# A change to a kernel

A Trainium2 kernel in raw Bass. Each change is traced through the code before it is run; then its result is given, and at the end why.

## The inputs

From the reference program:

~~~python
kernel_name = 'mk_decoder_postln_d1_seqx_r4_7f9eba'
~~~

The reference program's inputs, by name, type and shape:

~~~text
x: float32 [32, 112, 256]
ctx_1024: float32 [32, 375, 256]
mask_BxSxS2_ff0: float32 [32, 112, 375]
L0_attn_norm1_w: float32 [256]
L0_attn_in_proj_w: float32 [1064, 256]
L0_attn_conv_w: float32 [544, 1, 4]
L0_attn_conv_b: float32 [544]
L0_attn_A_param: float32 [8, 16]
L0_attn_dt_bias: float32 [8]
L0_attn_D_skip: float32 [8]
L0_attn_out_proj_w: float32 [256, 512]
L0_attn_out_proj_b: float32 [256]
L0_attn_norm2_w: float32 [256]
L0_attn_fc1_w: float32 [1024, 256]
L0_attn_fc1_b: float32 [1024]
L0_attn_fc2_w: float32 [256, 1024]
L0_attn_fc2_b: float32 [256]
L0_xattn_ln_g: float32 [256]
L0_xattn_ln_b: float32 [256]
L0_xattn_cln_g: float32 [256]
L0_xattn_cln_b: float32 [256]
L0_xattn_Wq: float32 [256, 1024]
L0_xattn_Wkv: float32 [256, 128]
L0_xattn_Wout: float32 [1024, 256]
L0_xattn_W1: float32 [256, 2048]
L0_xattn_W2: float32 [1024, 256]
L0_ffn_w1: float32 [1024, 256]
L0_ffn_b1: float32 [1024]
L0_ffn_w2: float32 [256, 1024]
L0_ffn_b2: float32 [256]
~~~

## The kernel

This version passes the check below. Parts that the changes do not touch are left out, as marked.

~~~python
from contextlib import ExitStack
import numpy as np
import concourse.bass as bass
from concourse import mybir
FP32 = mybir.dt.float32
INT32 = mybir.dt.int32
FP16 = mybir.dt.float16
FP8 = mybir.dt.float8e4
ALU = mybir.AluOpType
ACT = mybir.ActivationFunctionType
B, S, D = 32, 112, 256
J = 375
GB = 4
NG = B // GB
T = GB * S
KD = D // 128
DIN, HM, NS, PH = 512, 8, 16, 64
KI = DIN // 128
NT = 3 + 2 * KI
TAPS = 4
Q = 16
NQ = S // Q
HALF = Q // 2
HID = 4 * D
KH = HID // 128
HA, DH = 16, 64
KA = HA * DH // 128
JT, JP = 3, 125
MAGIC = float(0x5F3759DF)
RMS_EPS, LN_EPS, BC_EPS = 1e-6, 1e-5, 1e-6
# ... lines 31 to 33 left out
    def __init__(self, sem, per, first=0, apart=None):
        self.sem, self.per, self.first, self.apart = sem, per, first, apart
    def value(self, i, k):
        return i * self.per + (k + self.first)
def hold(eng, count, i, k=0, apart=None):
    v = count.value(i, k)
    if isinstance(v, int) and v <= 0:
        return
    eng.wait_ge(count.sem, v)
    if apart is not None:
        eng.sem_inc(apart, 1)
RSQRT = 10
def rsqrt(dve, v, y, t, done, i, k):
    dve.tensor_scalar(y.bitcast(INT32), v.bitcast(INT32), -0.5, MAGIC, ALU.mult, ALU.add).then_inc(done.sem, 1)
    for step in range(3):
        hold(dve, done, i, k + 3 * step + 1)
        dve.tensor_tensor(t, y, y, ALU.mult).then_inc(done.sem, 1)
        hold(dve, done, i, k + 3 * step + 2)
        dve.scalar_tensor_tensor(out=t, in0=t, scalar=-0.5, in1=v, op0=ALU.mult, op1=ALU.mult).then_inc(done.sem, 1)
        hold(dve, done, i, k + 3 * step + 3)
        dve.scalar_tensor_tensor(out=y, in0=t, scalar=1.5, in1=y, op0=ALU.add, op1=ALU.mult).then_inc(done.sem, 1)
    hold(dve, done, i, k + RSQRT)
    return k + RSQRT
LN = 3 * GB + 1 + RSQRT
# ... lines 58 to 72 left out
def mixer(nc, ctx0, apart, X, ident, x_in, i_in, x_dram, w):
    ctx = ExitStack()
    with ctx:
        def sb(name, shape, dt=FP32):
            return ctx.enter_context(nc.sbuf_tensor(name, shape, dt))
        def count(name, per, first=0):
            return Count(ctx0.enter_context(nc.semaphore(name)), per, first, apart)
# ... lines 80 to 95 left out
        th = sb("m_th", [128, 2, T])
# ... lines 97 to 125 left out
        PS = ctx.enter_context(nc.psum_tensor("m_ps", [128, 8, 512], FP32))
# ... lines 127 to 140 left out
        a_th = count("a_th", 2 + 2 * KI)
        a_si = count("a_si", 2 + 2 * KI)
# ... lines 143 to 160 left out
        b_x1 = count("b_x1", 2 * 2)
        b_sq = count("b_sq", GB)
        b_nv = count("b_nv", 1 + RSQRT + GB)
        b_xt = count("b_xt", 1, 1)
        b_hn = count("b_hn", KD)
        b_f1 = count("b_f1", KH)
        b_gl = count("b_gl", KH, 1)
        b_f2 = count("b_f2", GB)
        b_r = count("b_r", 2 * 2)
        b_s = count("b_s", 2, 1)
        b_ln = count("b_ln", LN)
        block = ctx.enter_context(nc.Block())
        def bank(n):
            return PS[:, n, :]
        def blk(ap, l0, l1, step=1):
            return ap.rearrange("p c (k l) -> p c k l", l=Q)[:, :, :, l0:l1:step]
        @block.sync
        def _(sp):
            sp.dma_start(ident[:, :], w["ident"]).then_inc(i_in, 16)
            for dst, src in ((w_in[:, :, :], w["w_in"]), (cols[:, 0:33], w["cols"]), (cw[:, :, :], w["cw"]), (zg[0:S, 0:2, :], w["causal"])):
                sp.dma_start(dst, src).then_inc(s_w1.sem, 16)
            for dst, src in ((w_out[:, :, :], w["w_out"]), (bo[:, :], w["bo"]), (fc1[:, :, :], w["fc1"]), (fc2[:, :, :], w["fc2"]), (bf2[:, :], w["bf2"])):
                sp.dma_start(dst, src).then_inc(s_w2.sem, 16)
            with sp.Fori(1, NG) as i:
                hold(sp, x_in, i)
                sp.dma_start(X[:, bass.ds(i * GB, GB), :], x_dram[bass.ds(i * GB, GB), :, :].rearrange("b s d -> s b d")).then_inc(x_in.sem, 16)
        @block.tensor
        def _(pe):
            def turn_tokens(i):
                hold(pe, a_nv, i, 1 + RSQRT + GB)
                hold(pe, b_s, i - 1)
                for k in range(KD):
                    for b in range(GB):
                        last = pe.transpose(bank(6 + k)[:, b * S:(b + 1) * S], xs[:, b, k * 128:(k + 1) * 128], ident[0:S, 0:S])
                last.then_inc(a_xt.sem, 1)
            def in_tile(n, to):
                for k in range(KD):
                    last = pe.matmul(to, w_in[:, k, n * 128:(n + 1) * 128], xn[:, k, :], start=(k == 0), stop=(k == KD - 1))
                last.then_inc(a_proj.sem, 1)
            def dt_tile(i):
                hold(pe, a_xn, i, KD)
                in_tile(0, bank(6)[:, 0:T])
            def stage_a(i):
                hold(pe, b_mc, i)
                hold(pe, b_yt, i)
                for n in range(1, NT):
                    if n >= 5:
                        done, k = ((a_cv, 3), (a_cv, 6), (a_si, 3), (a_si, 4), (a_si, 5), (a_si, 6))[n - 5]
                        hold(pe, done, i, k)
                    in_tile(n, bank(n % 4)[:, 0:T])
                    if n == 6:
                        hold(pe, a_bsq, i, 2)
                        for c in range(2):
                            for b in range(GB):
                                last = pe.matmul(bank(5)[0:S, c * GB + b:c * GB + b + 1], th[:, c, b * S:(b + 1) * S], head0,
                                                 start=True, stop=True)
                        last.then_inc(a_bst.sem, 1)
                    if n == 9:
                        hold(pe, a_rr, i, 1 + RSQRT)
                        for c in range(2):
                            for b in range(GB):
                                last = pe.matmul(bank(4 + c)[:, b * S:(b + 1) * S], rr[:, c * GB + b:c * GB + b + 1].to_broadcast([S, 128]),
                                                 ident[0:S, 0:S], start=True, stop=True)
                            last.then_inc(a_bb.sem, 1)
            def turn_u(i):
                hold(pe, a_si, i, 2 + 2 * KI)
                for b in range(GB):
                    if b >= 2:
                        hold(pe, a_uTc, i, b - 1)
                    for k in range(KI):
                        last = pe.transpose(bank(b % 2)[0:S, k * 128:(k + 1) * 128], ua[:, k, b * S:(b + 1) * S], ident[:, :])
                    last.then_inc(a_uT.sem, 1)
            def stage_b1(i, more=True):
                hold(pe, a_Lm, i, 2 * HM)
                hold(pe, a_R, i, a_R.per)
                hold(pe, b_gl, i)
                hold(pe, a_uTc, i, GB)
                def scan_out(b):
                    hold(pe, b_mc, i, 2 * b + 2)
                    if b >= 2:
                        hold(pe, b_yt, i, KI * (b - 1))
                    for h in range(HM):
                        last = pe.matmul(bank(4 + b % 2)[PH * (h % 2):PH * (h % 2) + PH, (h // 2) * S:(h // 2 + 1) * S],
                                         uT[:, b, h * PH:(h + 1) * PH], MTs[:, b % 2, :, h, :], start=True, stop=True)
                    last.then_inc(b_y.sem, 1)
                for b in range(GB):
                    for half, blocks in enumerate((range(0, 4), range(4, NQ))):
                        if b >= 2:
                            hold(pe, b_mc, i, 2 * (b - 2) + half + 1)
                        for j in blocks:
                            for c in range(2):
                                last = pe.matmul(bank(2 * (b % 2) + half)[0:S, (j % 4) * 128:(j % 4 + 1) * 128],
                                                 Rb[:, c, b, j * S:(j + 1) * S], Lm[:, c, b * NQ + j, :, :],
                                                 start=(c == 0), stop=(c == 1))
                        last.then_inc(b_mt.sem, 1)
                    if more and b == 3:
                        dt_tile(i + 1)
                    if b >= 1:
                        scan_out(b - 1)
                    if more and b == 2:
                        turn_tokens(i + 1)
                scan_out(GB - 1)
            def out_project(i, more=True):
                hold(pe, b_s, i)
                if more:
                    hold(pe, a_abs, i + 1, 1)
                    hold(pe, a_rl, i + 1, 1)
                for b in range(GB):
                    hold(pe, b_yg, i, b + 1)
                    for k in range(KI):
                        last = pe.matmul(bank(6 + b // 2)[0:S, (b % 2) * D:(b % 2 + 1) * D], yg[:, k, b * S:(b + 1) * S], w_out[:, k, :],
                                         start=(k == 0), stop=(k == KI - 1))
                    last.then_inc(b_op.sem, 1)
            def hidden(i, more=True):
                hold(pe, b_nv, i, 1 + RSQRT + GB)
                for k in range(KD):
                    for b in range(GB):
                        last = pe.transpose(bank(6 + k)[:, b * S:(b + 1) * S], xs[:, b, k * 128:(k + 1) * 128], ident[0:S, 0:S])
                last.then_inc(b_xt.sem, 1)
                hold(pe, b_hn, i, KD)
                for n in range(KH):
                    if n == 2:
                        if more:
                            hold(pe, a_dB, i + 1, 2)
                        else:
                            hold(pe, b_yt, i, b_yt.per)
                    if n >= 4:
                        hold(pe, b_gl, i, n - 3)
                    for k in range(KD):
                        last = pe.matmul(bank(4 + (n + 2) % 4)[:, 0:T], fc1[:, k, n * 128:(n + 1) * 128], xn[:, k, :],
                                         start=(k == 0), stop=(k == KD - 1))
                    last.then_inc(b_f1.sem, 1)
            def down(i):
                hold(pe, b_gl, i, KH)
                for b in range(GB):
                    for k in range(KH):
                        last = pe.matmul(bank(6 + b // 2)[0:S, (b % 2) * D:(b % 2 + 1) * D], gl[:, k, b * S:(b + 1) * S], fc2[:, k, :],
                                         start=(k == 0), stop=(k == KH - 1))
                    last.then_inc(b_f2.sem, 1)
            pe.sem_inc(b_xt.sem, 1)
            pe.wait_ge(i_in, 16)
            pe.wait_ge(s_w1.sem, 64)
            pe.wait_ge(s_w2.sem, 80)
            pe.wait_ge(s_prep.sem, 1)
            pe.wait_ge(s_zero.sem, 5)
            turn_tokens(0)
            dt_tile(0)
            stage_a(0)
            turn_u(0)
            with pe.Fori(0, NG - 1) as g:
                stage_b1(g)
                out_project(g)
                stage_a(g + 1)
                hidden(g)
                turn_u(g + 1)
                down(g)
            stage_b1(NG - 1, more=False)
            out_project(NG - 1, more=False)
            hidden(NG - 1, more=False)
            down(NG - 1)
        @block.scalar
        def _(act):
            def square_sums(i, src, done, dst):
                for b in range(GB):
                    if b >= 2:
                        hold(act, done, i, b - 1)
                    act.activation(th[0:S, b % 2, 0:D], src(b), ACT.Square, accum_out=dst[:, b:b + 1]).then_inc(done.sem, 1)
            def squares_a(i):
                act.wait_ge(x_in.sem, x_in.value(i, 16))
                hold(act, a_nv, i)
                square_sums(i, lambda b: X[:, bass.ds(i * GB + b, 1), :].rearrange("p o d -> p (o d)"), a_sq, st[:, 0:4])
            def normed_a(i):
                hold(act, a_xt, i, 1)
                for k in range(KD):
                    act.activation(xn[:, k, :], bank(6 + k)[:, 0:T], ACT.Copy, scale=n1w[:, k:k + 1]).then_inc(a_xn.sem, 1)
            def squares_b(i):
                hold(act, b_x1, i, 4)
                square_sums(i, lambda b: x1[:, b, :], b_sq, st[:, 4:8])
            def step_parts(i):
                hold(act, a_proj, i, 1)
                hold(act, a_Lm, i)
                act.activation(ew, bank(6)[:, 0:T], ACT.Abs, bias=dtb).then_inc(a_abs.sem, 1)
                hold(act, a_abs, i, 1)
                act.activation(ew, ew, ACT.Exp, scale=-1.0).then_inc(a_abs.sem, 1)
            def tiles_a(i, more=True):
                def tap(c, n, dst):
                    hold(act, a_proj, i, n + 1)
                    act.activation(dst, bank(n % 4)[:, 0:T], ACT.Identity, scale=cw[:, c, TAPS - 1:TAPS], bias=conv_b[:, c:c + 1]).then_inc(a_tap.sem, 1)
                def tanh_half(m, src, ready, k):
                    hold(act, ready, i, k)
                    if m >= 2:
                        hold(act, a_si, i, m - 1)
                    act.activation(th[:, m % 2, :], src, ACT.Tanh, scale=0.5).then_inc(a_th.sem, 1)
                hold(act, a_L, i)
                tap(0, 1, BCa[:, 0, :])
                tap(1, 2, BCa[:, 1, :])
                tanh_half(0, BCa[:, 0, :], a_cv, 3)
                tanh_half(1, BCa[:, 1, :], a_cv, 6)
                for c in range(2):
                    hold(act, a_si, i, c + 1)
                    act.activation(th[:, c, :], BCa[:, c, :], ACT.Square).then_inc(a_bsq.sem, 1)
                hold(act, a_bst, i, 1)
                for m in range(KI):
                    tanh_half(2 + m, bank((3 + m) % 4)[:, 0:T], a_proj, 4 + m)
                hold(act, b_yt, i)
                for m in range(KI + 1):
                    if m == 3 and more:
                        normed_b(i - 1)
                    if m < KI:
                        tap(2 + m, 3 + KI + m, ua[:, m, :])
                    if m >= 1:
                        tanh_half(2 + KI + m - 1, ua[:, m - 1, :], a_cv, 6 + 3 * m)
            def turned_u(i):
                for b in range(GB):
                    hold(act, a_uT, i, b + 1)
                    act.activation(uT[:, b, :], bank(b % 2)[0:S, :], ACT.Copy).then_inc(a_uTc.sem, 1)
            def heads(i):
                hold(act, a_L, i, 2)
                hold(act, b_mt, i)
                for c in range(2):
                    for h in range(HM):
                        act.activation(Lm[:, c, :, h, :], Lp[:, c, :].rearrange("p (k l) -> p k l", l=Q), ACT.Copy,
                                       scale=hmask[:, h:h + 1]).then_inc(a_Lm.sem, 1)
            def normed_b(i):
                hold(act, b_xt, i, 1)
                for k in range(KD):
                    act.activation(xn[:, k, :], bank(6 + k)[:, 0:T], ACT.Copy, scale=n2w[:, k:k + 1]).then_inc(b_hn.sem, 1)
            def hidden(i):
                for n in range(KH):
                    hold(act, b_f1, i, n + 1)
                    act.activation(gl[:, n, :], bank(4 + (n + 2) % 4)[:, 0:T], ACT.Gelu_apprx_tanh, bias=fb1[:, n:n + 1]).then_inc(b_gl.sem, 1)
            act.dma_start(X[:, 0:GB, :], x_dram[0:GB, :, :].rearrange("b s d -> s b d")).then_inc(x_in.sem, 16)
            act.sem_inc(b_gl.sem, 1)
            act.wait_ge(s_acol.sem, 2)
            act.wait_ge(s_zero.sem, 5)
            act.wait_ge(s_w1.sem, 64)
            act.wait_ge(s_w2.sem, 80)
            act.activation(w_out[:, :, :], w_out[:, :, :], ACT.Copy, scale=0.25).then_inc(s_prep.sem, 1)
            squares_a(0)
            normed_a(0)
            step_parts(0)
            tiles_a(0, more=False)
            turned_u(0)
            heads(0)
            with act.Fori(0, NG - 1) as g:
                squares_a(g + 1)
                normed_a(g + 1)
                step_parts(g + 1)
                squares_b(g)
                tiles_a(g + 1)
                hidden(g)
                turned_u(g + 1)
                heads(g + 1)
            squares_b(NG - 1)
            normed_b(NG - 1)
            hidden(NG - 1)
        @block.vector
        def _(dve):
            def scaled_tokens(i, sums, done, src, dst, waits):
                v, y, t = st[:, 8:12], st[:, 12:16], st[:, 16:20]
                waits()
                dve.tensor_scalar(v, sums, 1.0 / D, RMS_EPS, ALU.mult, ALU.add).then_inc(done.sem, 1)
                hold(dve, done, i, 1)
                n = rsqrt(dve, v, y, t, done, i, 1)
                for b in range(GB):
                    dve.tensor_scalar(dst[:, b, :], src(b), y[:, b:b + 1], None, ALU.mult).then_inc(done.sem, 1)
            def tokens_a(i):
                def ready():
                    hold(dve, a_sq, i, GB)
                    hold(dve, b_xt, i - 1)
                scaled_tokens(i, st[:, 0:4], a_nv, lambda b: X[:, bass.ds(i * GB + b, 1), :].rearrange("p o d -> p (o d)"), xs, ready)
            def step_relu(i):
                hold(dve, a_abs, i, 1)
                hold(dve, a_Lm, i)
                dve.tensor_scalar(relu, bank(6)[:, 0:T], dtb, 0.0, ALU.add, ALU.max).then_inc(a_rl.sem, 1)
            def tiles_a(i, more=True):
                def taps(c, n, dst):
                    hold(dve, a_tap, i, c + 1)
                    src = bank(n % 4)[:, 0:T].rearrange("p (b s) -> p b s", s=S)
                    acc = dst.rearrange("p (b s) -> p b s", s=S)
                    for k in range(1, TAPS):
                        if k > 1:
                            hold(dve, a_cv, i, 3 * c + k - 1)
                        dve.scalar_tensor_tensor(out=acc[:, :, k:S], in0=src[:, :, 0:S - k], scalar=cw[:, c, TAPS - 1 - k:TAPS - k],
                                                       in1=acc[:, :, k:S], op0=ALU.mult, op1=ALU.add).then_inc(a_cv.sem, 1)
                def silu(m, src, dst):
                    hold(dve, a_th, i, m + 1)
                    dve.scalar_tensor_tensor(out=dst, in0=th[:, m % 2, :], scalar=1.0, in1=src, op0=ALU.add, op1=ALU.mult).then_inc(a_si.sem, 1)
                taps(0, 1, BCa[:, 0, :])
                taps(1, 2, BCa[:, 1, :])
                silu(0, BCa[:, 0, :], BCa[:, 0, :])
                silu(1, BCa[:, 1, :], BCa[:, 1, :])
                if more:
                    tokens_b(i - 1)
                for m in range(KI):
                    silu(2 + m, bank((3 + m) % 4)[:, 0:T], zg[:, m, :])
                hold(dve, a_bst, i, 1)
                v, y, t = st[:, 20:28], rr[:, :], st[:, 28:36]
                dve.tensor_scalar(v, bank(5)[0:S, 0:8], 4.0 * BC_EPS, None, ALU.add).then_inc(a_rr.sem, 1)
                hold(dve, a_rr, i, 1)
                rsqrt(dve, v, y, t, a_rr, i, 1)
                scale_bc(i)
                for m in range(KI + 1):
                    if m < KI:
                        taps(2 + m, 3 + KI + m, ua[:, m, :])
                    if m >= 1:
                        silu(2 + KI + m - 1, ua[:, m - 1, :], ua[:, m - 1, :])
            def softplus(i):
                hold(dve, a_abs, i, 2)
                hold(dve, a_R, i)
                dve.tensor_scalar(Rs[:, :], ew, LOG1P[10], None, ALU.mult).then_inc(a_dt.sem, 1)
                n = 1
                for c in range(9, -1, -1):
                    hold(dve, a_dt, i, n)
                    dve.scalar_tensor_tensor(out=Rs[:, :], in0=Rs[:, :], scalar=LOG1P[c], in1=ew, op0=ALU.add, op1=ALU.mult).then_inc(a_dt.sem, 1)
                    n += 1
                hold(dve, a_dt, i, n)
                dve.tensor_tensor(D2[:, 1, :], Rs[:, :], relu, ALU.add).then_inc(a_dt.sem, 1)
            def factors(i):
                n = 11
                hold(dve, a_dt, i, n + 1)
                dve.tensor_scalar(D2[:, 0, :], D2[:, 1, :], na_col, None, ALU.mult).then_inc(a_dt.sem, 1)
                hold(dve, a_dt, i, n + 2)
                dve.tensor_tensor(Rs[:, :], D2[:, 0, :], D2[:, 1, :], ALU.mult).then_inc(a_dt.sem, 1)
                hold(dve, a_dt, i, n + 3)
                dve.tensor_scalar(Rs[:, :], Rs[:, :], -1.0, 1.0, ALU.mult, ALU.add).then_inc(a_dt.sem, 1)
                hold(dve, a_dt, i, n + 4)
                dve.reciprocal(Rs[:, :], Rs[:, :]).then_inc(a_dt.sem, 1)
                hold(dve, a_dt, i, n + 5)
                for c in range(2):
                    dve.tensor_tensor(E2[:, c, :], D2[:, c, :], Rs[:, :], ALU.mult).then_inc(a_dt.sem, 1)
            def scale_bc(i):
                hold(dve, a_bb, i, 2)
                hold(dve, a_dt, i, a_dt.per)
                dve.tensor_tensor(BCa[:, 1, :], bank(5)[:, 0:T], BCa[:, 1, :], ALU.mult).then_inc(a_dB.sem, 1)
                dve.tensor_tensor(dB[:, :], bank(4)[:, 0:T], BCa[:, 0, :], ALU.mult).then_inc(a_dB.sem, 1)
                hold(dve, a_dB, i, 2)
                dve.tensor_tensor(dB[:, :], dB[:, :], D2[:, 1, :], ALU.mult).then_inc(a_dB.sem, 1)
            def left(i):
                hold(dve, a_ch, i, a_ch.per)
                hold(dve, a_dB, i, 3)
                hold(dve, a_Lm, i)
                cn = BCa[:, 1:2, :]
                for src, l0, l1 in ((Gb, 0, HALF), (Fb, HALF, Q)):
                    dve.tensor_tensor(blk(Lp[:, :, :], l0, l1)[:, ::-1], blk(src[:, :, :], l0, l1), blk(cn, l0, l1).to_broadcast([128, 2, GB * NQ, HALF]),
                                      ALU.mult).then_inc(a_L.sem, 1)
            def causal_part(i, b):
                for half, (j0, j1) in enumerate(((0, 4), (4, NQ))):
                    hold(dve, b_mt, i, 2 * b + half + 1, apart=apart)
                    hold(dve, b_y, i, b - 1, apart=apart)
                    dve.copy_predicated(MTs[:, b % 2, j0:j1, :, :].rearrange("p j h l -> p (j h l)"), causal[:, j0:j1, :, :].rearrange("p j h l -> p (j h l)"),
                                        bank(2 * (b % 2) + half)[0:S, 0:(j1 - j0) * 128]).then_inc(b_mc.sem, 1)
            def stage_b1(i, more=True):
                def gate(b):
                    hold(dve, b_y, i, b + 1)
                    dst = yg[:, :, b * S:(b + 1) * S]
                    for k in range(KI):
                        dve.scalar_tensor_tensor(out=dst[:, k], in0=ua[:, k, b * S:(b + 1) * S], scalar=dskip[:, k:k + 1],
                                                 in1=bank(4 + b % 2)[:, k * S:(k + 1) * S], op0=ALU.mult, op1=ALU.add).then_inc(b_yt.sem, 1)
                    hold(dve, b_yt, i, KI * (b + 1))
                    dve.tensor_tensor(dst, dst, zg[:, :, b * S:(b + 1) * S], ALU.mult).then_inc(b_yg.sem, 1)
                for b in range(1, GB):
                    causal_part(i, b)
                    gate(b - 1)
                    if more and b == 1:
                        tokens_a(i + 1)
                if more:
                    step_relu(i + 1)
                gate(GB - 1)
            def mixed_b(i):
                for c in range(2):
                    hold(dve, b_op, i, 2 * c + 2)
                    dst = x1[:, 2 * c:2 * c + 2, :]
                    dve.tensor_tensor(dst, bank(6 + c)[0:S, :].rearrange("p (b d) -> p b d", d=D), X[:, bass.ds(i * GB + 2 * c, 2), :], ALU.add).then_inc(b_x1.sem, 1)
                    hold(dve, b_x1, i, 2 * c + 1)
                    dve.tensor_tensor(dst, dst, bo[:, :].unsqueeze(1).to_broadcast([S, 2, D]), ALU.add).then_inc(b_x1.sem, 1)
            def tokens_b(i, more=True):
                def ready():
                    hold(dve, b_sq, i, GB)
                    if more:
                        hold(dve, a_xt, i + 1, 1)
                scaled_tokens(i, st[:, 4:8], b_nv, lambda b: x1[:, b, :], xs, ready)
            def stage_b3(i, more=True):
                def ready(b):
                    if b % 2 == 0:
                        c = b // 2
                        hold(dve, b_f2, i, 2 * c + 2)
                        hold(dve, b_r, i, 4)
                        dst = x1[:, 2 * c:2 * c + 2, :]
                        dve.tensor_tensor(dst, bank(6 + c)[0:S, :].rearrange("p (b d) -> p b d", d=D), dst, ALU.add).then_inc(b_s.sem, 1)
                        hold(dve, b_s, i, c + 1)
                def between():
                    if more:
                        causal_part(i + 1, 0)
                layer_norm(dve, i, lambda b: x1[:, b, :], lambda b: X[:, bass.ds(i * GB + b, 1), :].rearrange("p o d -> p (o d)"),
                           bn, mv, st[:, 36:48], b_ln, ready, between=between)
            dve.sem_inc(b_s.sem, 1)
            dve.memset(MTs[:, :, :, :, :], 0.0).then_inc(s_zero.sem, 1)
            dve.wait_ge(s_w1.sem, 64)
            dve.tensor_copy(causal[:, :, :, :].rearrange("p j h l -> p (j h l)"), zg[0:S, 0:2, :].rearrange("p k t -> p (k t)")).then_inc(s_zero.sem, 1)
            dve.tensor_scalar(a_col, a_par, 0.0, None, ALU.max).then_inc(s_acol.sem, 1)
            dve.wait_ge(s_acol.sem, 1)
            dve.tensor_scalar(na_col, a_col, -1.0, None, ALU.mult).then_inc(s_acol.sem, 1)
            dve.wait_ge(s_acol.sem, 2)
            dve.wait_ge(s_w2.sem, 80)
            dve.wait_ge(s_zero.sem, 5)
            tokens_a(0)
            step_relu(0)
            softplus(0)
            factors(0)
            tiles_a(0, more=False)
            left(0)
            causal_part(0, 0)
            with dve.Fori(0, NG - 1) as g:
                stage_b1(g)
                softplus(g + 1)
                factors(g + 1)
                mixed_b(g)
                tiles_a(g + 1)
                left(g + 1)
                stage_b3(g)
            stage_b1(NG - 1, more=False)
            mixed_b(NG - 1)
            tokens_b(NG - 1, more=False)
            stage_b3(NG - 1, more=False)
        @block.gpsimd
        def _(pool):
            def chain(i):
                F, G = Fb[:, :, :], Gb[:, :, :]
                hold(pool, a_dt, i, a_dt.per)
                hold(pool, a_L, i)
                mid = slice(HALF - 1, HALF + 1)
                r = Rs[:, :].rearrange("p (k l) -> p k l", l=Q)
                fm = blk(F, HALF - 1, HALF + 1)
                pool.tensor_tensor(fm[:, 0], r[:, :, mid], ones[:, 0:56].rearrange("p (k l) -> p k l", l=2), ALU.mult).then_inc(a_ch.sem, 1)
                pool.tensor_tensor(fm[:, 1], blk(E2[:, :, :], HALF - 1, HALF + 1)[:, 1], ones[:, 0:56].rearrange("p (k l) -> p k l", l=2), ALU.mult).then_inc(a_ch.sem, 1)
                n = 2
                def pair(ap):
                    return ap.rearrange("p c (k l) -> p c k l", l=2)
                for k in range(1, HALF):
                    lo, hi = HALF - 1 - k, HALF + k
                    new, old = slice(lo, hi + 1, 2 * k + 1), slice(lo + 1, hi, 2 * k - 1)
                    fo, go = F.rearrange("p c (k l) -> p c k l", l=Q)[:, :, :, old], G.rearrange("p c (k l) -> p c k l", l=Q)[:, :, :, old]
                    fn, gn = F.rearrange("p c (k l) -> p c k l", l=Q)[:, :, :, new], G.rearrange("p c (k l) -> p c k l", l=Q)[:, :, :, new]
                    e2 = E2[:, :, :].rearrange("p c (k l) -> p c k l", l=Q)[:, :, :, new]
                    d2 = D2[:, :, :].rearrange("p c (k l) -> p c k l", l=Q)[:, :, :, old]
                    rk = r[:, :, new].unsqueeze(1).to_broadcast([128, 2, GB * NQ, 2])
                    hold(pool, a_ch, i, n)
                    pool.tensor_tensor(pair(tf[:, :, :]), fo, rk, ALU.mult)
                    pool.tensor_tensor(pair(tf2[:, :, :]), fo[:, ::-1], e2, ALU.mult)
                    pool.tensor_tensor(pair(tg[:, :, :]), go[:, ::-1], d2, ALU.mult).then_inc(a_ch.sem, 2)
                    hold(pool, a_ch, i, n + 2)
                    pool.tensor_tensor(fn, pair(tf[:, :, :]), pair(tf2[:, :, :]), ALU.add)
                    pool.tensor_tensor(gn, go, pair(tg[:, :, :]), ALU.subtract).then_inc(a_ch.sem, 2)
                    n += 4
            def right(i):
                F = Fb[:, :, :].rearrange("p c (b j l) -> p c b j l", b=GB, l=Q)
                G = Gb[:, :, :].rearrange("p c (b j l) -> p c b j l", b=GB, l=Q)
                hold(pool, a_ch, i, a_ch.per)
                f_hi, f_lo = F[:, :, :, 0:NQ - 1, Q - 1], F[:, :, :, 1:NQ, 0]
                na = na_col.unsqueeze(1).to_broadcast([128, GB, NQ - 1])
                one = ones[:, 0:1].unsqueeze(1).to_broadcast([128, GB, NQ - 1])
                pool.tensor_tensor(a_sm[:, 0], f_hi[:, 1], na, ALU.mult)
                pool.tensor_tensor(a_sm[:, 1], f_hi[:, 1], one, ALU.mult)
                pool.tensor_tensor(Ej[:, :, :, :], f_lo, f_hi[:, 0:1].to_broadcast([128, 2, GB, NQ - 1]), ALU.mult).then_inc(a_R.sem, 1)
                hold(pool, a_R, i, 1)
                pool.tensor_tensor(Xj[:, :, :, :], f_lo[:, ::-1], a_sm[:, :, :, :], ALU.mult).then_inc(a_R.sem, 1)
                hold(pool, a_R, i, 2)
                pool.tensor_tensor(Ej[:, :, :, :], Ej[:, :, :, :], Xj[:, :, :, :], ALU.add).then_inc(a_R.sem, 1)
                hold(pool, a_R, i, 3)
                pool.tensor_tensor(Xj[:, 0], Ej[:, 1], na, ALU.mult)
                pool.tensor_tensor(Xj[:, 1], Ej[:, 1], one, ALU.mult).then_inc(a_R.sem, 2)
                hold(pool, a_dB, i, 3)
                hold(pool, b_mt, i)
                d = dB[:, :].rearrange("p (b j l) -> p b j l", b=GB, l=Q)
                for c in range(2):
                    for src, l0 in ((F, 0), (G, HALF)):
                        dst = Rb[:, c, :, :].rearrange("p b (j s) -> p b j s", s=S + Q)[:, :, :, l0:l0 + HALF]
                        pool.tensor_tensor(dst, src[:, c, :, :, l0:l0 + HALF], d[:, :, :, l0:l0 + HALF], ALU.mult).then_inc(a_R.sem, 1)
                n = 9
                hold(pool, a_R, i, n)
                for j in range(1, NQ):
                    m = j * Q
                    old = Rb[:, :, :, (j - 1) * S:(j - 1) * S + m]
                    ec = Ej[:, 0:1, :, j - 1:j].to_broadcast([128, 2, GB, m])
                    xe = Xj[:, :, :, j - 1:j].to_broadcast([128, 2, GB, m])
                    pool.tensor_tensor(r1[:, :, :, 0:m], old, ec, ALU.mult)
                    pool.tensor_tensor(r2[:, :, :, 0:m], old[:, ::-1], xe, ALU.mult).then_inc(a_R.sem, 1)
                    n += 1
                    hold(pool, a_R, i, n)
                    pool.tensor_tensor(Rb[:, :, :, j * S:j * S + m], r1[:, :, :, 0:m], r2[:, :, :, 0:m], ALU.add).then_inc(a_R.sem, 1)
                    n += 1
                    hold(pool, a_R, i, n)
            def residuals_b(i):
                hold(pool, b_nv, i, b_nv.per)
                for c in range(2):
                    dst = x1[:, 2 * c:2 * c + 2, :]
                    pool.tensor_tensor(dst, dst, X[:, bass.ds(i * GB + 2 * c, 2), :], ALU.add).then_inc(b_r.sem, 1)
                    hold(pool, b_r, i, 2 * c + 1)
                    pool.tensor_tensor(dst, dst, bf2[:, :].unsqueeze(1).to_broadcast([S, 2, D]), ALU.add).then_inc(b_r.sem, 1)
            pool.memset(Rb[:, :, :, :], 0.0).then_inc(s_zero.sem, 1)
            pool.memset(ones[:, :], 1.0).then_inc(s_zero.sem, 1)
            gm = Gb[:, :, :].rearrange("p c (k l) -> p c k l", l=Q)[:, :, :, HALF - 1:HALF + 1]
            pool.memset(gm[:, 0], 1.0)
            pool.memset(gm[:, 1], 0.0).then_inc(s_zero.sem, 1)
            pool.wait_ge(s_zero.sem, 5)
            pool.wait_ge(s_acol.sem, 2)
            chain(0)
            right(0)
            with pool.Fori(0, NG - 1) as g:
                chain(g + 1)
                right(g + 1)
                residuals_b(g)
            residuals_b(NG - 1)
def cross_attention(nc, ctx0, apart, X, ident, ctx_dram, mask_dram, w):
    ctx = ExitStack()
    with ctx:
        def sb(name, shape, dt=FP32):
            return ctx.enter_context(nc.sbuf_tensor(name, shape, dt))
        def count(name, per, first=0):
            return Count(ctx0.enter_context(nc.semaphore(name)), per, first, apart)
        wq = sb("x_wq", [128, KD, HA * DH])
        wk = sb("x_wk", [128, KD, 128])
        wv = sb("x_wv", [128, KD, DH])
        w1 = sb("x_w1", [128, KD, 2 * HID])
        wo = sb("x_wo", [128, KA, D])
        w2 = sb("x_w2", [128, KH, D])
        cols = sb("x_cols", [128, 8])
        ln_g, ln_b, cg, cb = (cols[:, 2 * n:2 * n + 2] for n in range(4))
        st = sb("x_st", [128, 64])
        bn = sb("x_bn", [128, GB, 6])
        mv = sb("x_mv", [128, GB, 2])
        xs = sb("x_xs", [S, GB, D])
        xn = sb("x_xn", [128, KD, T])
        qT = sb("x_qT", [128, KA, T])
        th = sb("x_th", [128, 2, T])
        ff = sb("x_ff", [128, KH, T])
        cx = sb("x_cx", [JP, 2, JT, D])
        cT = sb("x_cT", [128, KD, J])
        kT = sb("x_kT", [128, 2, J])
        va = sb("x_va", [JP, 2, JT, DH + 1])
        mk = sb("x_mk", [S, 2, J])
        sm = sb("x_sm", [S, 3, J])
        mx = sb("x_mx", [S, GB * HA])
        pr = sb("x_pr", [S, 3, J])
        pT = sb("x_pT", [JP, 3, JT, S])
        rc = sb("x_rc", [S, 2, 4])
        On = sb("x_On", [S, 2, HA * DH])
        OT = sb("x_OT", [128, KA, S])
        so = sb("x_so", [S, GB, D])
        PS = ctx.enter_context(nc.psum_tensor("x_ps", [128, 8, 512], FP32))
        CLN = 3 * JT + 1 + RSQRT
        U = GB * HA
        l_w = count("x_w", 0)
        s_ones = count("x_ones", 0)
        s_half = count("x_half", 0)
        l_cx = [count(f"x_lcx{p}", 32) for p in range(2)]
        l_mk = [count(f"x_lmk{p}", 32) for p in range(2)]
        x_ln = count("x_ln", LN)
        x_xt = count("x_xt", 1, 1)
        x_xn = count("x_xn", KD)
        x_pr = count("x_pr", KA + 2 * KH, 0)
        x_q = count("x_q", KA)
        x_th = count("x_th", KH)
        x_sg = count("x_sg", KH)
        x_ff = count("x_ff", KH, 1)
        c_ln = count("c_ln", GB * CLN)
        c_tr = count("c_tr", 2 * GB, 3)
        c_cT = count("c_cT", 2 * GB)
        c_k = count("c_k", GB)
        c_kc = count("c_kc", GB)
        c_v = count("c_v", GB, 1)
        c_vc = count("c_vc", GB)
        n_mk = count("n_mk", GB)
        h_s = count("h_s", U, 17)
        h_m = count("h_m", U, 17)
        h_e = count("h_e", U, 3)
        h_t = count("h_t", U, 3)
        h_c = count("h_c", U, 3)
        h_o = count("h_o", U, 17)
        h_r = count("h_r", U // 4)
        h_n = count("h_n", U // 4, 3)
        o_t = count("o_t", 2 * GB, 3)
        o_c = count("o_c", 2 * GB)
        o_w = count("o_w", GB, 1)
        o_s = count("o_s", GB, 1)
        o_ln = count("o_ln", LN, 1)
        block = ctx.enter_context(nc.Block())
        def bank(n):
            return PS[:, n, :]
        def token(ap, i, b):
            return ap[:, bass.ds(i * GB + b, 1), :].rearrange("p o d -> p (o d)")
        OT0, OT1, WOUT, TR0, TR1, KEYS, VALS, CTX_LN = 5, 6, 8, 9, 10, 12, 13, 6
        @block.sync
        def _(sp):
            for dst, src in ((cols[:, :], w["x_cols"]), (wq[:, :, :], w["x_wq"]), (wk[:, :, :], w["x_wk"]), (wv[:, :, :], w["x_wv"]),
                             (w1[:, :, :], w["x_w1"]), (wo[:, :, :], w["x_wo"]), (w2[:, :, :], w["x_w2"])):
                sp.dma_start(dst, src).then_inc(l_w.sem, 16)
            with sp.Fori(0, NG) as i:
                for b in range(GB):
                    p = b % 2
                    hold(sp, c_tr, i, 2 * (b - 1))
                    sp.dma_start(cx[:, p, :, :], ctx_dram[bass.ds(i * GB + b, 1), :, :].rearrange("o (t p) d -> p (o t) d", p=JP)).then_inc(l_cx[p].sem, 16)
                    hold(sp, h_m, i, HA * (b - 1))
                    sp.dma_start(mk[:, p, :], mask_dram[bass.ds(i * GB + b, 1), :, :].rearrange("o s j -> s (o j)")).then_inc(l_mk[p].sem, 16)
        @block.gpsimd
        def _(pool):
            pool.memset(va[:, :, :, DH:DH + 1], 1.0).then_inc(s_ones.sem, 1)
            with pool.Fori(0, NG) as i:
                for b in range(GB):
                    hold(pool, l_mk[b % 2], i, 16 * (b // 2 + 1), apart=apart)
                    pool.tensor_scalar(mk[:, b % 2, :], mk[:, b % 2, :], -1.0, None, ALU.mult).then_inc(n_mk.sem, 1)
        @block.tensor
        def _(pe):
            def context(i, b, piece):
                if piece in (TR0, TR1):
                    k = int(piece == TR1)
                    if k == 0:
# ... lines 779 to 844 left out
            def scores(i, u):
                b, h = divmod(u, HA)
                p0 = DH * (h % 2)
                if u < 3:
                    hold(pe, x_ff, i, KH)
                if h == 0:
                    hold(pe, c_kc, i, b + 1)
                hold(pe, h_m, i, u - 2)
                pe.matmul(bank(u % 3)[0:S, 0:J], qT[p0:p0 + DH, h // 2, b * S:(b + 1) * S], kT[p0:p0 + DH, b % 2, :],
                          start=True, stop=True).then_inc(h_s.sem, 1)
            def turn(i, u):
                hold(pe, h_e, i, u + 1)
                hold(pe, h_c, i, u - 1)
                for t in range(JT):
                    last = pe.transpose(bank(3 + u % 2)[0:JP, t * S:(t + 1) * S], pr[:, u % 3, t * JP:(t + 1) * JP], ident[0:S, 0:S])
                last.then_inc(h_t.sem, 1)
            def times_v(i, u):
                b, h = divmod(u, HA)
                if h == 0:
                    hold(pe, c_vc, i, b + 1)
                hold(pe, h_c, i, u + 1)
                hold(pe, h_n, i, u // 4 - 1)
                for t in range(JT):
                    last = pe.matmul(bank(5 + (u // 4) % 2)[0:S, (u % 4) * (DH + 1):(u % 4 + 1) * (DH + 1)], pT[:, u % 3, t, :], va[:, b % 2, t, :],
                                     start=(t == 0), stop=(t == JT - 1))
                last.then_inc(h_o.sem, 1)
# ... lines 871 to 894 left out
            def context(i, b, piece):
                if piece in (TR0, TR1):
                    k = int(piece == TR1)
                    hold(act, c_tr, i, 2 * b + k + 1)
                    if k == 0:
                        hold(act, c_v, i, b)
                    act.activation(cT[:, k, :], bank(7)[:, 0:J], ACT.Identity, scale=cg[:, k:k + 1], bias=cb[:, k:k + 1]).then_inc(c_cT.sem, 1)
                elif piece == KEYS:
                    hold(act, c_k, i, b + 1)
                    hold(act, h_s, i, HA * (b - 1))
                    act.activation(kT[:, b % 2, :], bank(7)[:, 0:J], ACT.Copy).then_inc(c_kc.sem, 1)
            def result(i, b, piece):
                if piece in (OT0, OT1):
                    half = int(piece == OT1)
                    hold(act, o_t, i, 2 * b + half + 1)
                    hold(act, o_w, i, b)
                    act.activation(OT[:, 4 * half:4 * half + 4, :].rearrange("p k s -> p (k s)"), bank(7)[:, 0:4 * S], ACT.Copy).then_inc(o_c.sem, 1)
# ... lines 912 to 948 left out
        def _(dve):
            def context_norm(i, b):
                p = b % 2
                hold(dve, l_cx[p], i, 16 * (b // 2 + 1))
                layer_norm(dve, i, lambda t: cx[:, p, t, :], lambda t: cx[:, p, t, :], bn[0:JP], mv[0:JP], st[0:JP, 0:12], c_ln, lambda t: None,
                           width=JT, k0=CLN * b)
            def values(i, b):
                hold(dve, c_v, i, b + 1)
                hold(dve, h_o, i, HA * (b - 1))
                dve.tensor_copy(va[:, b % 2, :, 0:DH], bank(7)[0:JP, 0:JT * DH].rearrange("p (t d) -> p t d", d=DH)).then_inc(c_vc.sem, 1)
            def residual(i, b):
                hold(dve, o_w, i, b + 1)
                if b == 0:
                    hold(dve, o_ln, i)
                dve.tensor_tensor(so[:, b, :], bank(7)[0:S, 0:D], token(X, i, b), ALU.add).then_inc(o_s.sem, 1)
            def norm_heads(i, n):
                b, quad = divmod(n, 4)
                o = bank(5 + n % 2)[0:S, 0:4 * (DH + 1)].rearrange("p (h d) -> p h d", d=DH + 1)
                hold(dve, h_o, i, 4 * n + 4)
                dve.reciprocal(rc[:, n % 2, :], o[:, :, DH]).then_inc(h_r.sem, 1)
                hold(dve, h_r, i, n + 1)
                hold(dve, o_t, i, 2 * (b - 1))
                dst = On[:, b % 2, quad * 4 * DH:(quad + 1) * 4 * DH].rearrange("p (h d) -> p h d", d=DH)
                dve.tensor_tensor(dst, o[:, :, 0:DH], rc[:, n % 2, :].unsqueeze(2).to_broadcast([S, 4, DH]), ALU.mult).then_inc(h_n.sem, 1)
# ... lines 973 to 975 left out
            with dve.Fori(0, NG) as i:
# ... lines 977 to 988 left out
                for step in range(U + 4):
                    if step < U:
# ... lines 991 to 996 left out
                        dve.tensor_tensor_reduce(sm[:, u % 3, :], bank(u % 3)[0:S, 0:J], mk[:, b % 2, :], 1.0, 3.0e38, ALU.add, ALU.min,
                                                 mx[:, u:u + 1]).then_inc(h_m.sem, 1)
                    if step >= 7 and step % 4 == 3:
                        norm_heads(i, (step - 7) // 4)
                    b, h = divmod(step, HA)
                    if b < GB:
                        if b >= 1 and h == WOUT:
                            residual(i, b - 1)
                        if b < GB - 1 and h == CTX_LN:
                            context_norm(i, b + 1)
                        if b < GB - 1 and h == VALS:
                            values(i, b + 1)
                residual(i, GB - 1)
                layer_norm(dve, i, lambda b: so[:, b, :], lambda b: token(X, i, b), bn[0:S], mv[0:S], st[0:S, 32:44], o_ln,
                           lambda b: hold(dve, o_s, i, b + 1))
def quantized_ffn(nc, ctx0, apart, X, ident, out_dram, w):
    ctx = ExitStack()
    with ctx:
        def sb(name, shape, dt=FP32):
            return ctx.enter_context(nc.sbuf_tensor(name, shape, dt))
        def count(name, per, first=0):
            return Count(ctx0.enter_context(nc.semaphore(name)), per, first, apart)
# ... lines 1019 to 1032 left out
        PS = ctx.enter_context(nc.psum_tensor("f_ps", [128, 8, 512], FP32))
# ... lines 1034 to 1046 left out
        def bank(n):
            return PS[:, n, :]
        def token(ap, i, b):
            return ap[:, bass.ds(i * GB + b, 1), :].rearrange("p o d -> p (o d)")
        @block.sync
        def _(sp):
            for dst, src in ((w1[:, :, :], w["f_w1"]), (w2[:, :, :], w["f_w2"]), (b1[:, :], w["f_b1"]), (b2[:, :], w["f_b2"])):
                sp.dma_start(dst, src).then_inc(l_w.sem, 16)
            with sp.Fori(0, NG) as i:
                hold(sp, f_ln, i, LN)
                sp.dma_start(out_dram[bass.ds(i * GB, GB), :, :].rearrange("b s d -> s b d"), X[:, bass.ds(i * GB, GB), :]).then_inc(f_out.sem, 16)
            sp.wait_ge(f_out.sem, 16 * NG)
# ... lines 1059 to 1076 left out
            def down(i):
                hold(pe, f_hq, i, KH, apart=apart)
                for b in range(GB):
                    if b % 2 == 0:
                        hold(pe, f_oq, i, b // 2 - 1, apart=apart)
                    for k in range(KH):
                        last = pe.matmul(bank(6 + b // 2)[0:S, (b % 2) * D:(b % 2 + 1) * D], hq[:, k, b * S:(b + 1) * S], w2q[:, k, :],
                                         start=(k == 0), stop=(k == KH - 1))
                    last.then_inc(f_o.sem, 1)
# ... lines 1086 to 1089 left out
        def _(act):
            act.sem_inc(f_xn.sem, f_xn.first)
            act.sem_inc(f_hq.sem, f_hq.first)
            act.wait_ge(l_w.sem, 64)
            with act.Fori(0, NG) as i:
                hold(act, f_xt, i, 1)
                for k in range(KD):
                    act.activation(xn[:, k, :], bank(4 + k)[:, 0:T], ACT.Copy).then_inc(f_xn.sem, 1)
                for n in range(KH):
                    hold(act, f_h, i, n + 1, apart=apart)
                    act.activation(hq[:, n, :], bank(n % 4)[:, 0:T], ACT.Relu, bias=b1[:, n:n + 1], saturate=False).then_inc(f_hq.sem, 1)
# ... lines 1101 to 1119 left out
def program(nc, x, ctx_dram, mask_dram, w, out):
    with ExitStack() as ctx:
        X = ctx.enter_context(nc.sbuf_tensor("X", [S, B, D], FP32))
        ident = ctx.enter_context(nc.sbuf_tensor("ident", [128, 128], FP32))
        x_in = Count(ctx.enter_context(nc.semaphore("x_in")), 16)
        i_in = ctx.enter_context(nc.semaphore("i_in"))
        apart = ctx.enter_context(nc.semaphore("waits_apart"))
        mixer(nc, ctx, apart, X, ident, x_in, i_in, x, w)
        cross_attention(nc, ctx, apart, X, ident, ctx_dram, mask_dram, w)
        quantized_ffn(nc, ctx, apart, X, ident, out, w)
def lay_out(inp):
    f = {k: np.asarray(v) for k, v in inp.items()}
    out = {}
    def ktiles(a):
        return a.reshape(-1, 128, a.shape[1]).transpose(1, 0, 2)
    def cols(a):
        return a.reshape(-1, 128).T
    def rows(a):
        return np.broadcast_to(a[None, :], (S, a.shape[0]))
# ... lines 1139 to 1141 left out
    wi = np.concatenate([np.repeat(wd, NS, 0), np.tile(wb, (HM, 1)), np.tile(wc, (HM, 1)), z, u], 0)
    out["w_in"] = ktiles(wi.T)
    cwt = f["L0_attn_conv_w"][:, 0, :]
    cwt = np.concatenate([np.tile(cwt[DIN:DIN + NS], (HM, 1)), np.tile(cwt[DIN + NS:], (HM, 1)), cwt[:DIN]], 0)
    out["cw"] = ktiles(cwt)
    cb = f["L0_attn_conv_b"]
    cb = np.concatenate([np.tile(cb[DIN:DIN + NS], HM), np.tile(cb[DIN + NS:], HM), cb[:DIN]], 0)
# ... lines 1149 to 1175 left out
def kernel(**inputs):
# ... lines 1177 to 1180 left out
    def given(name, a):
        arrays[f"in_{name}"] = np.ascontiguousarray(a)
        return nc.dram_tensor(f"in_{name}", a.shape, mybir.dt.from_np(a.dtype), kind="ExternalInput").ap()
# ... lines 1184 to 1187 left out
    out = nc.dram_tensor("out", (B, S, D), FP32, kind="ExternalOutput").ap()
# ... lines 1189 to 1191 left out
~~~

## The check

Each version is built for the chip and then run in the instruction-level simulator with its race detector on. The run must end, and the outputs must be finite and agree with the reference within bounds. A version can fail by a data race, a semaphore race, a deadlock, NaN or inf, wrong values, a read of memory that it has not written, or a refusal by the build. The simulator fills memory that was never written with NaN and refuses most reads of bytes that still belong to an earlier tile.

## Change 1, to the kernel above

~~~diff
--- before.py
+++ after.py
@@ -360,11 +360,14 @@
                     hold(act, a_si, i, c + 1)
                     act.activation(th[:, c, :], BCa[:, c, :], ACT.Square).then_inc(a_bsq.sem, 1)
                 hold(act, a_bst, i, 1)
+                if more:
+                    squares_b(i - 1)
+                    hold(act, b_sq, i - 1, GB)
                 for m in range(KI):
                     tanh_half(2 + m, bank((3 + m) % 4)[:, 0:T], a_proj, 4 + m)
                 hold(act, b_yt, i)
                 for m in range(KI + 1):
-                    if m == 3 and more:
+                    if m == 1 and more:
                         normed_b(i - 1)
                     if m < KI:
                         tap(2 + m, 3 + KI + m, ua[:, m, :])
@@ -406,7 +409,6 @@
                 squares_a(g + 1)
                 normed_a(g + 1)
                 step_parts(g + 1)
-                squares_b(g)
                 tiles_a(g + 1)
                 hidden(g)
                 turned_u(g + 1)
@@ -451,9 +453,11 @@
                 silu(0, BCa[:, 0, :], BCa[:, 0, :])
                 silu(1, BCa[:, 1, :], BCa[:, 1, :])
                 if more:
-                    tokens_b(i - 1)
+                    mixed_b(i - 1)
                 for m in range(KI):
                     silu(2 + m, bank((3 + m) % 4)[:, 0:T], zg[:, m, :])
+                if more:
+                    tokens_b(i - 1)
                 hold(dve, a_bst, i, 1)
                 v, y, t = st[:, 20:28], rr[:, :], st[:, 28:36]
                 dve.tensor_scalar(v, bank(5)[0:S, 0:8], 4.0 * BC_EPS, None, ALU.add).then_inc(a_rr.sem, 1)
@@ -575,7 +579,6 @@
                 stage_b1(g)
                 softplus(g + 1)
                 factors(g + 1)
-                mixed_b(g)
                 tiles_a(g + 1)
                 left(g + 1)
                 stage_b3(g)
~~~

### Trace

1. The diff, in order.
 - ACT `tiles_a(i)`: after `hold(act, a_bst, i, 1)`, adds `squares_b(i - 1)` (reads x1, writes th[0:S, 0/1, 0:256] and st[:, 4:8]; b_x1, b_sq) and a self wait on b_sq.
 - ACT: `normed_b(i - 1)` moves from m == 3 to m == 1 (banks 6/7, xn, b_xt, b_hn).
 - ACT loop: the early `squares_b(g)` goes.
 - DVE `tiles_a`: `mixed_b(i - 1)` takes the place of `tokens_b(i - 1)`, which moves after silu 2..5 (banks 6/7, x1, X; st, xs, b_nv).
 - DVE loop: the early `mixed_b(g)` goes.

2. Is th free when squares_b writes it? Its last users are silu 0/1, the two Squares, and the PE matmuls on th. ACT held a_si 1 and 2 before the Squares, and `a_bst` is raised by the last of those matmuls; the tensor page has matmuls complete in program order. Both halves are free. Within square_sums, b=2 waits b_sq 1 and b=3 waits b_sq 2. Afterwards `hold(act, b_sq, i - 1, GB)` makes all four complete before tanh_half(2) overwrites th[:, 0].

3. Removing early squares_b(g) also removes its b_x1 wait between squares_a and tanh_half(0). Are squares_a's th writes still ordered? normed_a waits a_xt, which follows a_nv on DVE, which follows a_sq 4. All four squares_a writes are complete by then.

4. Does squares_b get its x1? DVE order is now taps 0/1, silu 0/1, mixed_b. For g=0, i=1: `hold(dve, b_op, 0, 2)` and then 4, raised by out_project(0), which PE issues before stage_a(1). out_project needs a_abs, a_rl and b_yg, all from before tiles_a(1). mixed_b raises b_x1 to 4, as squares_b waits. The middle trip g=3 needs b_x1 = 16 and the last, g=6, needs 28; per is 4, so these match.

5. Could banks 6/7 be overwritten before the later mixed_b reads them? stage_a writes banks 0 to 3 plus 4/5. The next writer of 6/7 is hidden(g), behind `hold(pe, b_nv, i, 1 + RSQRT + GB)`; tokens_b raises that after mixed_b and b_sq. Closed by that hold. A bank conflict is ruled out too: ACT's reads of bank 6 in step_parts ended before out_project.

6. Does PE circle with ACT or DVE? Trip i=1: n=5 waits a_cv 3 and n=6 a_cv 6, both before mixed_b. PE then waits a_bsq 2, from ACT after a_si 2, and raises a_bst. ACT runs squares_b, then tanh 2..5 with a_proj 4..7, where n=6 gives 7. DVE silu 2..5 raise a_si 3..6, releasing n=7,8,9; after n=9 PE waits a_rr 11. DVE reaches rr after tokens_b, which waits b_sq (ACT finished it before tanh 2) and a_xt(i), long met. PE then raises a_bb, and n=10 has a_si 6. No cycle.

7. Does normed_b at m == 1 hang or overwrite xn early? It waits b_xt(i-1), raised after hidden's transposes, which PE issues after stage_a's n=10. Up to there PE needs a_si 6, a_rr and b_nv, none of which needs an ACT tap of u. tap(2) at m=0 needs a_proj 8, from n=7. Since b_xt follows n=10 in PE order, every in_tile has finished reading xn. Hidden writes bank 6 only after b_hn 2. Its n=2 waits a_dB 2, which DVE gives in scale_bc before u's taps; n=4 waits b_gl, from ACT after tiles_a, whose taps depend only on DVE.

8. xs, st and x1. tokens_b's xs write still waits a_xt(i); tokens_a(i+1) waits b_xt(i-1). st[:, 4:8] is rewritten only after b_x1 of the new group, which DVE raises after the older tokens_b read. Pool's residuals_b waits full b_nv, which follows b_sq, so squares_b's x1 reads are over. Pool's order chain, right, residuals_b needs a_dt, a_dB 3 and then b_nv, all reachable; `left` waits a_ch only.

9. Index: mixed_b(i - 1) with i = g+1 slices X at (g+1-1)*4+2c, at most 26, size 2, below 32. Operands are those of the old call. The first group has more=False and the last keeps its epilogue calls, so each group gets one mixed_b, one squares_b and one tokens_b. layer_norm's body is left out and untouched.

10. Weighing: no fault was found. The riskiest new access is squares_b writing th in mid-tile, closed by `hold(act, a_bst, i, 1)` before it and the b_sq hold after it. Next is late mixed_b on banks 6/7, closed by hidden's b_nv hold. The forecast is a pass.

Verdict before the run: it passes the check (chance of passing: 91 in 100).

### Result

The version passed the check.

## Why change 1 passed

A near version failed with a data race:

~~~text
RaceCondition: Single-core race (core 0)
WRITE(m_th) without proper synchronization with prior op WRITE(m_th) which is Activation instruction #65, but this WRITE is only synchronized with Activation instructions through #64.
Prior Instruction I-933 : ACT Activation wait:S[b_sq]>=R[Activation_tmp_930] out=[dt.float32@m_th_set:[[896, 112], [1, 256]], dt.float32@m_st_set+6:[[64, 112], [1, 1]]] in=[dt.float32@m_x1_set+512:[[1024, 112], [1, 256]], 0, 1, 0] func=ActivationFunctionType.Square  update:S[b_sq]++1
[cut]
~~~

From that version to this one:

~~~diff
--- before.py
+++ after.py
@@ -363,4 +363,5 @@
                 if more:
                     squares_b(i - 1)
+                    hold(act, b_sq, i - 1, GB)
                 for m in range(KI):
                     tanh_half(2 + m, bank((3 + m) % 4)[:, 0:T], a_proj, 4 + m)
~~~

The easiest place to break was `th`. `squares_b(i - 1)` now runs just before `tanh_half(2 + m, ...)`, and both write halves 0 and 1 of `th`.

Inside `square_sums` only `b >= 2` waits, for `b - 1`. The last square therefore starts with b_sq 2 of its group confirmed, and squares 2 and 3 are unconfirmed when it is issued. The next writer, `tanh_half(2)`, waits for a_proj 4 and a_si 1, and neither follows those squares.

The near version's message fits this. The prior instruction reads `m_x1_set+512` and accumulates into `m_st_set+6`, so it is square b=2, on half 0 of `m_th`. The racing write is likely `tanh_half(2)`, which the shown text does not name. The versions differ only by `hold(act, b_sq, i - 1, GB)`, which confirms all four squares.

The rule comes from the message: a ScalarE write to bytes that an earlier ScalarE instruction wrote needs a wait or an explicit drain that covers the prior write. The ScalarE page says that back-to-back ACTIVATEs overlap. In the kernel before the change, `tap(0, ...)` and the `a_cv` wait likely made the round trip that covered the early squares.

The late `mixed_b` is safe because `hidden` waits for b_nv before it writes banks 6 and 7. The simulator pass leaves the chip unsettled.

The trace in hindsight. The forecast was right, and step 2 decided it: it named the overwrite of `th[:, 0]` and the new hold that closes it.

Step 7 is false in "Hidden writes bank 6 only after b_hn 2": its transposes write `bank(6 + k)` before `hold(pe, b_hn, i, KD)`. Only the fc1 matmuls come after that hold. Step 7 is also false in "whose taps depend only on DVE": ACT's `tap` waits for a_proj, which PE raises. PE issues those tiles in `stage_a`, before `hidden`, so no cycle arises.

Step 8 is false in "`left` waits a_ch only": it also holds a_dB 3 and a_Lm. Those come from `scale_bc` and from the earlier `heads`, so no cycle arises.

The recounts of b_x1 (16 and 28), a_proj 8, a_rr 11 and X start 26 hold. The pass settles the deadlock questions of steps 6 and 7 for the simulator. The declarations of x1, xs and st and the per-group counts of a_proj, a_rr and b_op are in left-out lines, so the trace took them as given.

To carry over. When a block that writes shared scratch on ScalarE is moved directly before another writer of it on the same engine, check that a wait covers the block's last writes, not only those its inner double-buffer waits confirm.
